# A change to a kernel

A Trainium2 kernel in raw Bass. Each change is traced through the code before it is run; then its result is given, and at the end why.

## The inputs

From the reference program:

~~~python
kernel_name = 'mk_decoder_preln_d1_seqx_r8_440bf5'
~~~

The reference program's inputs, by name, type and shape:

~~~text
x: float32 [32, 64, 512]
ctx_1024: float32 [32, 64, 128]
L0_attn_Wq_d: float32 [512, 12]
L0_attn_bq_d: float32 [12]
L0_attn_W_qk: float32 [12, 128]
L0_attn_b_qk: float32 [128]
L0_attn_Wkv_d: float32 [512, 4]
L0_attn_bkv_d: float32 [4]
L0_attn_Wv_u: float32 [4, 512]
L0_attn_bv_u: float32 [512]
L0_attn_Wo: float32 [512, 512]
L0_attn_bo: float32 [512]
L0_xattn_Wq: float32 [64, 64]
L0_xattn_Wk: float32 [64, 64]
L0_xattn_Wv: float32 [64, 64]
L0_xattn_Wskip: float32 [64, 64]
L0_ffn_lora_A: float32 [8, 16, 512]
L0_ffn_lora_B: float32 [8, 512, 16]
L0_ffn_W: float32 [512, 512]
L0_ffn_bias: float32 [512]
L0_ffn_lora_weights: float32 [8]
~~~

## The kernel

This version passes the check below. Parts that the changes do not touch are left out, as marked.

~~~python
from contextlib import ExitStack
import concourse.bass as bass
from concourse import mybir
F32 = mybir.dt.float32
BF16 = mybir.dt.bfloat16
ALU = mybir.AluOpType
ACT = mybir.ActivationFunctionType
AX_X = mybir.AxisListType.X
P = 128
B, S, D = 32, 64, 512
PAIRS = B * S // P
DC = D // P
H, LAT, QL = 32, 4, 12
HP = H // 2
HD = D // H
CD, CM = S, P
NL, RANK, ALPHA = 8, 16, 32
EPS = 1e-5
# ... lines 19 to 24 stand in the diff
def decoder(nc, io):
    x_d = io["x"].rearrange("b s d -> (b s) d")
    ctx_d = io["ctx_1024"].rearrange("b c m -> (b c) m")
    out_d = io["out"].rearrange("b s d -> (b s) d")
    es = ExitStack()
    with es:
        def sb(name, shape, dt=F32):
# ... lines 32 to 42 stand in the diff
        meanw = sb("meanw", [P, P])
        wqd = sb("wqd", [P, DC, QL])
        w13 = sb("w13", [QL + 1, P])
# ... lines 46 to 55 stand in the diff
        hmask = sb("hmask", [P, DC, H])
        vbd = sb("vbd", [P, DC, H, LAT])
# ... lines 58 to 61 left out
        mout = sb("mout", [P, D])
        cvec = sb("cvec", [P, D])
# ... lines 64 to 73 left out
        lbT = sb("lbT", [P, D])
        lw = sb("lw", [NL, 1])
        spread = sb("spread", [NL, P])
        coef = sb("coef", [P, 1])
        weff = sb("weff", [P, DC, D])
# ... lines 79 to 81 left out
        xin = two("xin", [P, D])
        st1 = sb("st1", [P, 6])
        mv1 = sb("mv1", [P, 2])
        rs1 = sb("rs1", [P, 2])
# ... lines 86 to 98 stand in the diff
        qst = two("qst", [P, H * S], BF16)
        mx0 = two("mx0", [P, 2, HP])
# ... lines 101 to 107 left out
        x1 = sb("x1", [P, D])
        st2 = sb("st2", [P, 6])
        mv2 = two("mv2", [P, 2])
        ve2 = sb("ve2", [P, 1])
        rs2 = two("rs2", [P, 1])
        x1c = two("x1c", [P, D])
        cin = two("cin", [P, CM])
# ... lines 115 to 122 stand in the diff
        pvn = sb("pvn", [P, DC, 2, CD])
        x2T = two("x2T", [P, DC, P])
# ... lines 125 to 128 left out
        x2s = sb("x2s", [P, D])
        x2b = sb("x2b", [P, D])
        y = two("y", [P, D])
        q_scr = [nc.dram_tensor(f"q_scr{u}", (2 * NPART, P, S), BF16, kind="Internal").ap() for u in range(2)]
# ... lines 133 to 142 stand in the diff
        ld_c = [sem(f"s_cin{u}") for u in range(2)]
        q_out = [sem(f"s_qout{u}") for u in range(2)]
        q_in = [sem(f"s_qin{u}") for u in range(2)]
# ... lines 146 to 166 stand in the diff
        @block.sync
        def _(sp):
            sp.dma_start(wqd[:], io["L0_attn_Wq_d"].rearrange("(c p) k -> p c k", p=P)).then_inc(s["ld_attn"], 16)
            sp.dma_start(w13[0:QL, :], io["L0_attn_W_qk"]).then_inc(s["ld_attn"], 16)
# ... lines 171 to 186 stand in the diff
                    sp.dma_start(m_scr[u], mx0T[u][:]).then_inc(m_out[u], 16)
                    sp.wait_ge(m_out[u], nth(n, 1))
                    sp.nop(nofuse=True)
                    for b in range(2):
                        sp.dma_start(qst[u][64 * b + KROWS:64 * b + KALL, :],
                                     m_scr[u].rearrange("(b a h) q -> b a (h q)", b=2, a=NPART)[b]).then_inc(m_in[u], 16)
                def p1_q(n, u):
# ... lines 194 to 200 stand in the diff
                    sp.wait_ge(q_out[u], nth(n, 1))
                    sp.nop(nofuse=True)
                    if has(n, u, 2):
                        sp.wait_ge(s["b0_1"], done(n, u, 2))
                        sp.nop(nofuse=True)
                    for b in range(2):
                        rows = q_scr[u][NPART * b:NPART * (b + 1)].rearrange("a (j h) q -> (a j) (h q)", j=LAT)
# ... lines 208 to 232 stand in the diff
        @block.gpsimd
        def _(pool):
            nc.gpsimd.memset(bq13[:], 1.0).then_inc(s["prep_pool"], 1)
            nc.gpsimd.memset(identf[:], 0.0)
            nc.gpsimd.memset(mhalf[:], -0.5)
# ... lines 238 to 244 stand in the diff
            for u in range(2):
# ... lines 246 to 255 stand in the diff
                                    pattern=[[-1, P]], channel_multiplier=1).then_inc(s["prep_pool"], 1)
# ... lines 257 to 266 stand in the diff
            def rstd(ve, var, out, wait_var, ve_done, rs_done, n, u):
                pool.wait_ge(s[wait_var], done(n, u))
                nc.gpsimd.tensor_tensor(ve, var, epsc[:], ALU.add).then_inc(s[ve_done], 1)
                pool.wait_ge(s[ve_done], done(n, u))
                nc.gpsimd.tensor_tensor(out, ve, mhalf[:], ALU.pow).then_inc(s[rs_done], 1)
            def step(r, n):
                def p1_rstd(n, u):
                    rstd(rs1[:, 1:2], mv1[:, 1:2], rs1[:, 0:1], "mv1", "ve1", "rs1", n, u)
                def p1_residual(n, u):
                    if not has(n, u, 1):
                        pool.wait_ge(s["cvec"], 1)
                    if has(n, u, 2):
                        pool.wait_ge(s["x1"], done(n, u, 2))
# ... lines 280 to 315 stand in the diff
                    nc.gpsimd.tensor_tensor(parts[0], x, one, ALU.mult).then_inc(s[h], 1)
                    pool.wait_ge(s[h], done(n, u))
                    nc.gpsimd.tensor_tensor(rest, x, parts[0], ALU.subtract).then_inc(s[rr], 1)
# ... lines 319 to 322 left out
                def p2_split(n, u):
                    if has(n, u, 1):
                        pool.wait_ge(s["mT0"], done(n, u, 1))
                    split(mx0[u][:], ones[:, 0:2 * HP].rearrange("p (b h) -> p b h", b=2), [mp0[:, :, k, :] for k in range(NPART)], mr0[:],
                          ("mx0_0", "mx0_1"), "mh0", "mm0", "mr0", "ml0", n, u)
                def p3_rstd(n, u):
                    if has(n, u, 2):
                        pool.wait_ge(s["rmat"], done(n, u, 2))
                        pool.wait_ge(s["g"], done(n, u, 2))
# ... lines 332 to 339 stand in the diff
                    rstd(ve3[:], mv3[:, 1:2], rs3[:], "mv3", "ve3", "rs3", n, u)
                def p5_bias(n, u):
                    pool.wait_ge(s["x2s"], done(n, u))
# ... lines 343 to 364 stand in the diff
        @block.scalar
        def _(act):
            act.dma_start(wvu[:], io["L0_attn_Wv_u"]).then_inc(s["ld_vo"], 16)
# ... lines 368 to 379 left out
            act.dma_start(lw[:], io["L0_ffn_lora_weights"].rearrange("(n a) -> n a", a=1)).then_inc(s["ld_ffn"], 16)
            act.dma_start(fbias[:], io["L0_ffn_bias"].rearrange("(a n) -> a n", a=1).broadcast_to([P, D])).then_inc(s["ld_ffn"], 16)
            act.wait_ge(s["wqdT_ps"], 1)
# ... lines 383 to 392 stand in the diff
                nc.scalar.copy(kq[q_, q_], M[2][q_, 0:64])
                nc.scalar.copy(wvbd[q_, q_], M[2][q_, 64:128])
                fin = nc.scalar.copy(wsbd[q_, q_], M[2][q_, 128:192])
            fin.then_inc(s["xw"], 1)
            act.wait_ge(s["mout_ps"], 1)
            nc.scalar.copy(mout[:], M[3][:]).then_inc(s["mout"], 1)
            for k in range(DC):
# ... lines 400 to 420 stand in the diff
                        act.wait_ge(s["b0_1"], done(n, u, 2))
                    nc.scalar.copy(cst[u][:], M[0][:].bitcast(BF16)[:, 0:P]).then_inc(s["cst"], 1)
                def p2_max(n, u):
                    act.wait_ge(s["mT0"], done(n, u))
                    if has(n, u, 2):
                        act.wait_ge(m_out[u], nth(n - 1, 1))
                    nc.scalar.copy(mx0T[u][:], M[1][:].bitcast(BF16)[0:2 * NPART * HP, 0:P]).then_inc(s["mx0T"], 1)
                def p3_exp(n, u, k):
                    act.wait_ge(s[f"b0_{k}"], done(n, u))
                    if has(n, u, 1):
                        act.wait_ge(s["pv0"], done(n, u, 1))
                    nc.scalar.activation(p0[:, k * WIDE:(k + 1) * WIDE], W[k][:], ACT.Exp,
                                         scale=float(LAT) ** -0.5).then_inc(s[f"e0_{k}"], 1)
                def p3_ctx(n, u):
                    act.wait_ge(s["ctxTb"], done(n, u))
                    if has(n, u, 1):
                        act.wait_ge(s["o"], done(n, u, 1))
                    nc.scalar.copy(ctxT[0:64, :], M[1][0:64, 0:P]).then_inc(s["ctx_lo"], 1)
                    nc.scalar.copy(ctxT[64:128, :], M[2][64:128, 0:P]).then_inc(s["ctx_hi"], 1)
# ... lines 440 to 448 left out
                def p4_exp(n, u):
                    act.wait_ge(s["xb"], done(n, u))
                    if has(n, u, 1):
                        act.wait_ge(s["pv1"], done(n, u, 1))
                    nc.scalar.activation(pt[:].rearrange("p b n -> p (b n)"), W[1][:], ACT.Exp,
                                         scale=float(CD) ** -0.5).then_inc(s["e1"], 1)
                def p5_x2(n, u):
                    act.wait_ge(s["x2"], done(n, u))
                    act.wait_ge(s["st3"], done(n, u))
# ... lines 458 to 493 stand in the diff
                ins = nc.vector.tensor_tensor(vbd[:, c], hmask[:, c].unsqueeze(2).broadcast_to([P, H, LAT]),
                                              wvuT[:, c].unsqueeze(1).broadcast_to([P, H, LAT]), ALU.mult)
            ins.then_inc(s["vbd"], 1)
            dve.wait_ge(s["coef"], 1)
            dve.wait_ge(s["lbT_ps"], 1)
            nc.vector.tensor_scalar(lbT[:], W[0][:, 0:D], coef[:], None, ALU.mult).then_inc(s["lbT"], 1)
            dve.wait_ge(s["cvec_ps"], 1)
            nc.vector.tensor_tensor(cvec[:], W[0][:, 512:1024], bo[:], ALU.add).then_inc(s["cvec"], 1)
# ... lines 502 to 504 left out
                nc.vector.tensor_tensor(weff[:, k], M[k % 2][:], weff[:, k], ALU.add).then_inc(s["weff"], 1)
            dve.wait_ge(s["wmean_ps"], 1)
            for k in range(DC):
                nc.vector.tensor_tensor(weff[:, k], weff[:, k], M[2][:], ALU.subtract).then_inc(s["wcen"], 1)
            def step(r, n):
                def p1_norm(n, u):
# ... lines 511 to 514 left out
                    nc.vector.bn_aggr(mv1[:], st1[:]).then_inc(s["mv1"], 1)
                def p1_xn(n, u):
                    dve.wait_ge(s["rs1"], done(n, u))
# ... lines 518 to 523 stand in the diff
                        dve.wait_ge(s["ml0"], done(n, u, 2))
                    nc.vector.tensor_reduce(mx0[u][:, b, :], W[b][:].rearrange("p (h k) -> p h k", k=S), AX_X, ALU.max)\
                        .then_inc(s[f"mx0_{b}"], 1)
                def p3_ctx(n, u):
# ... lines 528 to 535 left out
                def p3_x1(n, u):
                    dve.wait_ge(s["o"], done(n, u))
                    dve.wait_ge(s["x0b"], done(n, u))
                    nc.vector.tensor_tensor(x1[:], M[2][:], x0b[u][:], ALU.add).then_inc(s["x1"], 1)
# ... lines 540 to 550 left out
                    nc.vector.tensor_scalar(x1c[u][:], x1[:], mv2[u][:, 0:1], None, ALU.subtract).then_inc(s["x1c"], 1)
                def p4_max(n, u):
                    dve.wait_ge(s["xa"], done(n, u))
                    if has(n, u, 1):
# ... lines 555 to 560 stand in the diff
                        dve.wait_ge(s["skip"], done(n, u, 1))
                    nc.vector.scalar_tensor_tensor(rmat[:], wsbd[:], rs2[u][:], identf[:], ALU.mult, ALU.add).then_inc(s["rmat"], 1)
                def p4_x2(n, u):
# ... lines 564 to 577 left out
                def p5_stats(n, u):
# ... lines 579 to 585 left out
                def p5_y(n, u):
                    dve.wait_ge(s["ffn"], done(n, u))
                    dve.wait_ge(s["rs3"], done(n, u))
                    dve.wait_ge(s["x2b"], done(n, u))
# ... lines 590 to 617 stand in the diff
            mm = nc.tensor.matmul
            tr = nc.tensor.transpose
            pe.wait_ge(s["prep_pool"], 4)
# ... lines 621 to 625 left out
            pe.wait_ge(s["ld_ffn"], 128)
            for c in range(DC):
                ins = tr(M[1][:, c * LAT:(c + 1) * LAT], wvu[:, c * P:(c + 1) * P], identf[0:LAT, 0:LAT])
# ... lines 629 to 635 stand in the diff
                ins = mm(M[0][:, c * P:(c + 1) * P], wqdT[:, c * P:(c + 1) * P], w13p[0:QL, :], start=True, stop=True)
            ins.then_inc(s["wqc_ps"], 1)
            pe.wait_ge(s["ld_x"], 112)
# ... lines 639 to 665 left out
            ins.then_inc(s["wmean_ps"], 1)
            pe.wait_ge(s["wcen"], DC)
# ... lines 668 to 674 stand in the diff
                    ins.then_inc(s["xT"], 1)
# ... lines 676 to 688 stand in the diff
                        pe.wait_ge(s["pvn" if b == 0 else "e1"], done(n, u, 3))
                    elif has(n, u, 2):
# ... lines 691 to 695 left out
                    rows = slice(64 * b, 64 * b + KROWS)
# ... lines 697 to 700 left out
                def p2_maxT(n, u):
# ... lines 702 to 742 left out
                def p3_out(n, u):
                    pe.wait_ge(s["ctx_lo"], done(n, u))
                    pe.wait_ge(s["ctx_hi"], done(n, u))
                    mm(M[2][:], ctxT[:], mout[:], start=True, stop=True).then_inc(s["o"], 1)
                def p4_gv(n, u):
                    pe.wait_ge(s["x1"], done(n, u))
                    pe.wait_ge(ld_c[u], nth(n, 1))
                    mm(M[2][:, 0:CM], kq[:], cin[u][:], start=True, stop=True)
                    mm(M[2][:, CM:CM + P], cin[u][:], wvbd[:], start=True, stop=True).then_inc(s["gv"], 1)
                def p4_a(n, u):
# ... lines 753 to 758 left out
                    for b in range(2):
                        rows = slice(64 * b, 64 * b + 64)
                        for c in range(DC):
                            col = b * 512 + c * P
                            ins = mm(W[0][:, col:col + P], x1c[u][rows, c * P:(c + 1) * P], g[rows, :], start=True, stop=True)
                    ins.then_inc(s["xa"], 1)
                def p4_b(n, u):
                    if not last(n, u):
                        pe.wait_ge(s["e0_1"], done(n, u, -1))
                    else:
# ... lines 769 to 783 stand in the diff
                    pe.wait_ge(s["rmat"], done(n, u))
                    for c in range(DC):
                        ins = mm(M[3][:, c * P:(c + 1) * P], x1c[u][:, c * P:(c + 1) * P], rmat[:], start=True, stop=True)
                    ins.then_inc(s["skip"], 1)
                def p4_values(n, u):
# ... lines 789 to 791 left out
                    for b in range(2):
                        for c in range(DC):
                            col = b * 512 + c * (CD + 1)
                            ins = mm(W[0][:, col:col + CD + 1], pt[:, b, c * P:(c + 1) * P], v65[u][:, b, :], start=True, stop=True)
                    ins.then_inc(s["pv1"], 1)
                def p5_x2(n, u):
                    pe.wait_ge(s["x2T"], done(n, u))
# ... lines 799 to 843 stand in the diff
        "L0_xattn_Wv", "L0_xattn_Wskip", "L0_ffn_lora_A", "L0_ffn_lora_B", "L0_ffn_W", "L0_ffn_bias",
        "L0_ffn_lora_weights"]
def kernel(**inputs):
# ... lines 847 to 851 left out
    arrays, io = {}, {}
    for name in _INS:
        a = _np.ascontiguousarray(inputs[name])
        arrays[f"in_{name}"] = a
        io[name] = nc.dram_tensor(f"in_{name}", a.shape, _mybir.dt.from_np(a.dtype), kind="ExternalInput").ap()
# ... lines 857 to 860 left out
~~~

## The check

Each version is built for the chip and then run in the instruction-level simulator with its race detector on. The run must end, and the outputs must be finite and agree with the reference within bounds. A version can fail by a data race, a semaphore race, a deadlock, NaN or inf, wrong values, a read of memory that it has not written, or a refusal by the build. The simulator fills memory that was never written with NaN and refuses most reads of bytes that still belong to an earlier tile. The race detector takes semaphore waits and drains, with what follows from them, as order. Queue order serves between TensorE's matmuls and transposes, except in the row-tile case below; on another engine it does not order a compute instruction's write after an earlier compute instruction's read, whatever the distance. It also counts as data races, when nothing orders them, two engines on one PSUM bank and 32-partition quadrant, reads included; two matmuls from different row tiles of one tiling mode into one bank and quadrant; and two Pool instructions in which different Q7 cores both read or both write the same 16 partitions, the cores being counted from each operand's start partition. A wait on an engine's compute instruction covers its earlier compute instructions. Most reads of SBUF or PSUM bytes last written under another tensor's name are refused, padding included.

## Change 1, to the kernel above

~~~diff
--- before.py
+++ after.py
@@ -19,6 +19,7 @@
 NPART = 3
 KROWS = NPART * NPART * LAT
 KALL = KROWS + NPART
+MROWS = DC * 2 * NPART
 WIDE = 2 * 512
 def done(n, u, back=0):
     return 2 * n + (u + 1 - back)
@@ -32,11 +33,14 @@
             return es.enter_context(nc.sbuf_tensor(name, shape, dt))
         def sem(name):
             return es.enter_context(nc.semaphore(name))
+        cmask = sb("cmask", [MROWS, DC, P])
+        bsel4 = sb("bsel4", [MROWS, DC, 2])
+        nsel = sb("nsel", [MROWS, 2])
+        nselb = sb("nselb", [MROWS, 2], BF16)
         identf = sb("identf", [P, P])
         ident = sb("ident", [P, P], BF16)
-        negid = sb("negid", [P, P], BF16)
         half36 = sb("half36", [P, 2, KROWS], BF16)
-        half5 = sb("half5", [P, 2, LAT + 1])
+        half5 = sb("half5", [P, 2, LAT])
         mhalf = sb("mhalf", [P, 1])
         epsc = sb("epsc", [P, 1])
         ones = sb("ones", [P, P])
@@ -46,10 +50,8 @@
         w13p = sb("w13p", [QL + 1, P])
         bq13 = sb("bq13", [QL + 1, 1])
         wqdT = sb("wqdT", [QL, D])
-        wqc = sb("wqc", [P, DC, P])
-        bqc = sb("bqc", [P, 1])
-        wkv = sb("wkv", [P, DC, LAT])
-        bkv = sb("bkv", [P, LAT])
+        wqc = sb("wqc", [P, DC, P + LAT])
+        bqc = sb("bqc", [P, P + LAT])
         wvu = sb("wvu", [LAT, D])
         vT = sb("vT", [P, DC * LAT + DC])
         wvuT = vT[:, 0:DC * LAT].rearrange("p (c j) -> p c j", j=LAT)
@@ -86,13 +88,10 @@
         xn = two("xn", [P, D])
         x0b = two("x0b", [P, D])
         xnT = sb("xnT", [P, DC, P])
-        q32 = sb("q32", [P, P])
-        qr = sb("qr", [P, 2, S])
+        qc = sb("qc", [P, P + LAT])
+        qr = sb("qr", [P, P + LAT])
+        qcp = sb("qcp", [P, NPART, P + LAT], BF16)
         qpart = two("qpart", [P, 2, NPART, S], BF16)
-        c32 = sb("c32", [P, LAT])
-        c5 = sb("c5", [P, LAT + 1])
-        cr = sb("cr", [P, LAT])
-        cs = sb("cs", [P, NPART, NPART, LAT], BF16)
         ctile = two("ctile", [P, 2, S], BF16)
         cbd = two("cbd", [P, 2, LAT + 1])
         cst = two("cst", [P, P], BF16)
@@ -115,8 +114,9 @@
         g = sb("g", [P, CM])
         v65 = two("v65", [P, 2, CD + 1])
         mx1 = sb("mx1", [P, 2, DC])
-        mr1 = sb("mr1", [P, 2, DC])
-        mp1 = sb("mp1", [P, NPART, 2, DC], BF16)
+        mr1 = sb("mr1", [P, DC, 2])
+        mp1 = sb("mp1", [P, DC, 2, NPART], BF16)
+        mexp = sb("mexp", [MROWS, DC, P], BF16)
         pt = sb("pt", [P, 2, D])
         rmat = sb("rmat", [P, P])
         rden1 = sb("rden1", [P, 2, DC])
@@ -133,10 +133,10 @@
         m_scr = [nc.dram_tensor(f"m_scr{u}", (2 * NPART * HP, P), BF16, kind="Internal").ap() for u in range(2)]
         W = [es.enter_context(nc.psum_tensor(f"wide{k}", [P, WIDE], F32)) for k in range(2)]
         M = [es.enter_context(nc.psum_tensor(f"bank{k}", [P, 512], F32)) for k in range(4)]
-        names = """ld_attn ld_vo ld_x ld_ffn prep_pool wqdT_ps wvuT_ps cols_ps wqc_ps xw_ps lbT_ps mout_ps w13p halves cvec_ps wT_ps lora_ps wmean_ps wqdT wvuT coef wqc xw mout wT vbd lbT cvec weff wcen
-        st1 mv1 ve1 rs1 xn xT xnT x0b qc q32 qh c32 qr qm ql c5 ch cr cm cl cbd ctile cstT cst
+        names = """ld_attn ld_vo ld_x ld_ffn prep_pool wqdT_ps wvuT_ps cols_ps wqc_ps xw_ps lbT_ps mout_ps w13p halves bsel4 nsel nselb cvec_ps wT_ps lora_ps wmean_ps wqdT wvuT coef wqc xw mout wT vbd lbT cvec weff wcen
+        st1 mv1 ve1 rs1 xn xT xnT x0b qc_ps qc qh qr qm ql cbd ctile qT qpart cstT cst
         a0_0 a0_1 mx0_0 mx0_1 mh0 mr0 mm0 ml0 mT0 mx0T b0_0 b0_1 e0_0 e0_1 pv0 rden0 ctxn ctxTa ctxTb ctx_lo ctx_hi
-        o x1 st2 mv2 ve2 rs2 x1c gv g v xa mx1 mh1 mr1 mm1 ml1 xb e1 rmat skip pv1 rden1 pvn x2T
+        o x1 st2 mv2 ve2 rs2 x1c gv g v xa mx1 mh1 mr1 mm1 ml1 mT1 mexp xb e1 rmat skip pv1 rden1 pvn x2T
         x2 st3 mv3 ve3 rs3 x2s ffn x2b y"""
         s = {n: sem("s_" + n) for n in names.split()}
         ld_x = [sem(f"s_xin{u}") for u in range(2)]
@@ -146,21 +146,22 @@
         m_out = [sem(f"s_mout{u}") for u in range(2)]
         m_in = [sem(f"s_min{u}") for u in range(2)]
         y_out = [sem(f"s_stored{u}") for u in range(2)]
-        steps = PAIRS + 4
+        PHASES = 6
+        FIRST = PHASES + 2
         def run(eng, step):
             def pairs(i):
-                return [(i - k) // 2 if 0 <= i - k < PAIRS else None for k in range(5)]
-            for i in range(6):
+                return [(i - k) // 2 if 0 <= i - k < PAIRS else None for k in range(PHASES)]
+            for i in range(FIRST):
                 step(i % 2, pairs(i))
-            with eng.Fori(3, PAIRS // 2) as j:
+            with eng.Fori(FIRST // 2, PAIRS // 2) as j:
                 for r in range(2):
-                    step(r, [j + (r - k) // 2 if (r - k) // 2 else j for k in range(5)])
-            for i in range(PAIRS, steps):
+                    step(r, [j + (r - k) // 2 if (r - k) // 2 else j for k in range(PHASES)])
+            for i in range(PAIRS, PAIRS + PHASES - 1):
                 step(i % 2, pairs(i))
         def has(n, u, back):
             return not isinstance(n, int) or 2 * n + u >= back
-        def last(n, u):
-            return isinstance(n, int) and 2 * n + u == PAIRS - 1
+        def last(n, u, ahead=1):
+            return isinstance(n, int) and 2 * n + u + ahead >= PAIRS
         def nth(n, k):
             return n * (16 * k) + 16 * k
         block = es.enter_context(nc.Block())
@@ -171,16 +172,9 @@
             sp.dma_start(w13[QL:QL + 1, :], io["L0_attn_b_qk"].rearrange("(a n) -> a n", a=1)).then_inc(s["ld_attn"], 16)
             sp.wait_ge(s["prep_pool"], 1)
             sp.dma_start(bq13[0:QL, :], io["L0_attn_bq_d"].rearrange("(n a) -> n a", a=1)).then_inc(s["ld_attn"], 16)
-            sp.dma_start(wkv[:], io["L0_attn_Wkv_d"].rearrange("(c p) k -> p c k", p=P)).then_inc(s["ld_attn"], 16)
-            sp.dma_start(bkv[:], io["L0_attn_bkv_d"].rearrange("(a n) -> a n", a=1).broadcast_to([P, LAT])).then_inc(s["ld_attn"], 16)
+            sp.dma_start(wqc[:, :, P:P + LAT], io["L0_attn_Wkv_d"].rearrange("(c p) k -> p c k", p=P)).then_inc(s["ld_attn"], 16)
+            sp.dma_start(bqc[:, P:P + LAT], io["L0_attn_bkv_d"].rearrange("(a n) -> a n", a=1).broadcast_to([P, LAT])).then_inc(s["ld_attn"], 16)
             def step(r, n):
-                def p1_load(n, u):
-                    if has(n, u, 2):
-                        sp.wait_ge(s["xn"], done(n, u, 2))
-                        sp.nop(nofuse=True)
-                        sp.wait_ge(s["x0b"], done(n, u, 2))
-                        sp.nop(nofuse=True)
-                    sp.dma_start(xin[u][:], x_d[bass.ds((n * 2 + u) * P, P), :]).then_inc(ld_x[u], 16)
                 def p2_max(n, u):
                     sp.wait_ge(s["mx0T"], done(n, u))
                     sp.nop(nofuse=True)
@@ -194,7 +188,7 @@
                     if has(n, u, 2):
                         sp.wait_ge(q_in[u], nth(n - 1, 6))
                         sp.nop(nofuse=True)
-                    sp.wait_ge(s["ql"], done(n, u))
+                    sp.wait_ge(s["qpart"], done(n, u))
                     sp.nop(nofuse=True)
                     sp.dma_start(q_scr[u].rearrange("k p q -> p k q"),
                                  qpart[u][:].rearrange("p b a q -> p (b a) q")).then_inc(q_out[u], 16)
@@ -208,25 +202,16 @@
                         for part in range(NPART):
                             r0 = 64 * b + part * NPART * LAT
                             sp.dma_start(qst[u][r0:r0 + NPART * LAT, :], rows).then_inc(q_in[u], 16)
-                def p4_load(n, u):
-                    if has(n, u, 2):
-                        sp.wait_ge(s["gv"], done(n, u, 2))
-                        sp.nop(nofuse=True)
-                    sp.dma_start(cin[u][:], ctx_d[bass.ds((n * 2 + u) * P, P), :]).then_inc(ld_c[u], 16)
                 def p5_store(n, u):
                     sp.wait_ge(s["y"], done(n, u))
                     sp.nop(nofuse=True)
                     sp.dma_start(out_d[bass.ds((n * 2 + u) * P, P), :], y[u][:]).then_inc(y_out[u], 16)
-                if n[0] is not None:
-                    p1_load(n[0], r)
                 if n[2] is not None:
-                    p4_load(n[2], r)
-                if n[1] is not None:
-                    p2_max(n[1], 1 - r)
-                if n[0] is not None:
-                    p1_q(n[0], r)
-                if n[4] is not None:
-                    p5_store(n[4], r)
+                    p2_max(n[2], r)
+                if n[1] is not None:
+                    p1_q(n[1], 1 - r)
+                if n[5] is not None:
+                    p5_store(n[5], 1 - r)
             run(sp, step)
             for u in range(2):
                 sp.wait_ge(y_out[u], nth(PAIRS // 2 - 1, 1))
@@ -238,7 +223,6 @@
             nc.gpsimd.memset(epsc[:], EPS)
             nc.gpsimd.memset(ones[:], 1.0)
             nc.gpsimd.memset(meanw[:], 1.0 / D)
-            nc.gpsimd.memset(c5[:], 1.0)
             for t_ in (half36, half5, kq, wvbd, wsbd):
                 nc.gpsimd.memset(t_[:], 0.0)
             nc.gpsimd.memset(spread[:], 1.0)
@@ -246,10 +230,17 @@
                 nc.gpsimd.memset(ctile[u][:], 0.0)
                 nc.gpsimd.memset(qst[u][:], 0.0)
                 nc.gpsimd.memset(v65[u][:], 1.0)
+                nc.gpsimd.memset(cbd[u][:], 0.0)
+            nc.gpsimd.memset(cmask[:], 1.0)
+            nc.gpsimd.memset(bsel4[:], 1.0)
             nc.gpsimd.memset(hmask[:], 1.0).then_inc(s["prep_pool"], 1)
             pool.wait_ge(s["prep_pool"], 2)
             nc.gpsimd.affine_select(out=hmask[:], in_=hmask[:], compare_op=ALU.is_ge, fill=0.0, base=0,
                                     pattern=[[P, DC], [-HD, 2], [-2 * HD, HP]], channel_multiplier=1)
+            nc.gpsimd.affine_select(out=cmask[:], in_=cmask[:], compare_op=ALU.is_ge, fill=0.0, base=0,
+                                    pattern=[[-2 * NPART, DC], [0, P]], channel_multiplier=1)
+            nc.gpsimd.affine_select(out=bsel4[:], in_=bsel4[:], compare_op=ALU.is_ge, fill=0.0, base=0,
+                                    pattern=[[-2 * NPART, DC], [-NPART, 2]], channel_multiplier=1)
             nc.gpsimd.affine_select(out=spread[:], in_=spread[:], compare_op=ALU.is_ge, fill=0.0, base=0,
                                     pattern=[[1, P]], channel_multiplier=-RANK)
             nc.gpsimd.affine_select(out=identf[:], in_=identf[:], compare_op=ALU.not_equal, fill=1.0, base=0,
@@ -257,10 +248,13 @@
             pool.wait_ge(s["prep_pool"], 3)
             nc.gpsimd.affine_select(out=hmask[:], in_=hmask[:], compare_op=ALU.is_ge, fill=0.0, base=HD - 1,
                                     pattern=[[-P, DC], [HD, 2], [2 * HD, HP]], channel_multiplier=-1)
+            nc.gpsimd.affine_select(out=cmask[:], in_=cmask[:], compare_op=ALU.is_ge, fill=0.0, base=2 * NPART - 1,
+                                    pattern=[[2 * NPART, DC], [0, P]], channel_multiplier=-1)
+            nc.gpsimd.affine_select(out=bsel4[:], in_=bsel4[:], compare_op=ALU.is_ge, fill=0.0, base=NPART - 1,
+                                    pattern=[[2 * NPART, DC], [NPART, 2]], channel_multiplier=-1).then_inc(s["bsel4"], 1)
             nc.gpsimd.affine_select(out=spread[:], in_=spread[:], compare_op=ALU.is_ge, fill=0.0, base=RANK - 1,
                                     pattern=[[-1, P]], channel_multiplier=RANK)
-            nc.gpsimd.tensor_copy(ident[:], identf[:])
-            nc.gpsimd.tensor_scalar(negid[:], identf[:], -1.0, 0.0, ALU.mult, ALU.add).then_inc(s["prep_pool"], 1)
+            nc.gpsimd.tensor_copy(ident[:], identf[:]).then_inc(s["prep_pool"], 1)
             pool.wait_ge(s["ld_attn"], 96)
             nc.gpsimd.tensor_copy(w13p[:].rearrange("c (j h) -> c j h", j=LAT),
                                   w13[:].rearrange("c (h j) -> c j h", j=LAT)).then_inc(s["w13p"], 1)
@@ -280,36 +274,28 @@
                     pool.wait_ge(ld_x[u], nth(n, 1))
                     nc.gpsimd.tensor_tensor(x0b[u][:], xin[u][:], cvec[:], ALU.add).then_inc(s["x0b"], 1)
                 def p1_q(n, u):
+                    one = ones[:, 0:1].broadcast_to([P, P + LAT])
                     pool.wait_ge(s["qh"], done(n, u))
-                    nc.gpsimd.tensor_tensor(qr[:], q32[:].rearrange("p (b q) -> p b q", b=2), qpart[u][:, :, 0, :], ALU.subtract).then_inc(s["qr"], 1)
+                    if has(n, u, 1):
+                        pool.wait_ge(s["qT"], done(n, u, 1))
+                    nc.gpsimd.tensor_tensor(qr[:], qc[:], qcp[:, 0, :], ALU.subtract).then_inc(s["qr"], 1)
+                    if has(n, u, 2):
+                        pool.wait_ge(s["pv0"], done(n, u, 2))
+                    nc.gpsimd.tensor_tensor(cbd[u][:, :, 0:LAT], qc[:, P:P + LAT].unsqueeze(1).broadcast_to([P, 2, LAT]),
+                                            half5[:], ALU.mult).then_inc(s["cbd"], 1)
                     pool.wait_ge(s["qr"], done(n, u))
-                    nc.gpsimd.tensor_tensor(qpart[u][:, :, 1, :], qr[:], ones[:].rearrange("p (b q) -> p b q", b=2), ALU.mult).then_inc(s["qm"], 1)
+                    nc.gpsimd.tensor_tensor(qcp[:, 1, :], qr[:], one, ALU.mult).then_inc(s["qm"], 1)
                     pool.wait_ge(s["qm"], done(n, u))
-                    nc.gpsimd.tensor_tensor(qpart[u][:, :, 2, :], qr[:], qpart[u][:, :, 1, :], ALU.subtract).then_inc(s["ql"], 1)
-                def p1_c(n, u):
-                    pool.wait_ge(s["c32"], done(n, u))
-                    nc.gpsimd.tensor_tensor(c5[:, 0:LAT], c32[:], bkv[:], ALU.add).then_inc(s["c5"], 1)
-                    pool.wait_ge(s["c5"], done(n, u))
-                    c_all = c5[:, 0:LAT].unsqueeze(1).broadcast_to([P, NPART, LAT])
-                    r_all = cr[:].unsqueeze(1).broadcast_to([P, NPART, LAT])
-                    ones12 = ones[:, 0:NPART * LAT].rearrange("p (a j) -> p a j", j=LAT)
-                    nc.gpsimd.tensor_tensor(cs[:, 0], c_all, ones12, ALU.mult).then_inc(s["ch"], 1)
-                    if has(n, u, 2):
-                        pool.wait_ge(s["pv0"], done(n, u, 2))
-                    nc.gpsimd.tensor_tensor(cbd[u][:], c5[:].unsqueeze(1).broadcast_to([P, 2, LAT + 1]),
-                                            half5[:], ALU.mult).then_inc(s["cbd"], 1)
-                    pool.wait_ge(s["ch"], done(n, u))
-                    nc.gpsimd.tensor_tensor(cr[:], c5[:, 0:LAT], cs[:, 0, 0], ALU.subtract).then_inc(s["cr"], 1)
-                    pool.wait_ge(s["cr"], done(n, u))
-                    nc.gpsimd.tensor_tensor(cs[:, 1], r_all, ones12, ALU.mult).then_inc(s["cm"], 1)
-                    pool.wait_ge(s["cm"], done(n, u))
-                    nc.gpsimd.tensor_tensor(cs[:, 2], r_all, cs[:, 1], ALU.subtract).then_inc(s["cl"], 1)
-                    pool.wait_ge(s["cl"], done(n, u))
+                    nc.gpsimd.tensor_tensor(qcp[:, 2, :], qr[:], qcp[:, 1, :], ALU.subtract).then_inc(s["ql"], 1)
                     if has(n, u, 2):
                         pool.wait_ge(s["cstT"], done(n, u, 2))
-                    nc.gpsimd.tensor_tensor(ctile[u][:, :, 0:KROWS],
-                                            cs[:].rearrange("p b a j -> p (b a j)").unsqueeze(1).broadcast_to([P, 2, KROWS]),
-                                            half36[:], ALU.mult).then_inc(s["ctile"], 1)
+                    pool.wait_ge(s["ql"], done(n, u))
+                    for b in range(2):
+                        ins = nc.gpsimd.tensor_tensor(
+                            ctile[u][:, b, 0:KROWS].rearrange("p (k a j) -> p k a j", k=NPART, a=NPART),
+                            qcp[:, :, P:P + LAT].unsqueeze(2).broadcast_to([P, NPART, NPART, LAT]),
+                            half36[:, b, :].rearrange("p (k a j) -> p k a j", k=NPART, a=NPART), ALU.mult)
+                    ins.then_inc(s["ctile"], 1)
                 def split(x, one, parts, rest, sx, h, mid, rr, low, n, u):
                     for k in sx:
                         pool.wait_ge(s[k], done(n, u))
@@ -332,8 +318,9 @@
                     rstd(ve2[:], mv2[u][:, 1:2], rs2[u][:], "mv2", "ve2", "rs2", n, u)
                 def p4_split(n, u):
                     if has(n, u, 1):
-                        pool.wait_ge(s["xb"], done(n, u, 1))
-                    split(mx1[:], ones[:, 0:2 * DC].rearrange("p (b c) -> p b c", b=2), [mp1[:, k] for k in range(NPART)], mr1[:], ("mx1",), "mh1", "mm1", "mr1", "ml1", n, u)
+                        pool.wait_ge(s["mT1"], done(n, u, 1))
+                    split(mx1[:].rearrange("p b c -> p c b"), ones[:, 0:2 * DC].rearrange("p (c b) -> p c b", b=2),
+                          [mp1[:, :, :, k] for k in range(NPART)], mr1[:], ("mx1",), "mh1", "mm1", "mr1", "ml1", n, u)
                 def p5_rstd(n, u):
                     if has(n, u, 1):
                         pool.wait_ge(s["y"], done(n, u, 1))
@@ -343,22 +330,22 @@
                     if has(n, u, 1):
                         pool.wait_ge(s["y"], done(n, u, 1))
                     nc.gpsimd.tensor_tensor(x2b[:], x2s[:], fbias[:], ALU.add).then_inc(s["x2b"], 1)
+                if n[2] is not None:
+                    p2_split(n[2], r)
+                if n[1] is not None:
+                    p1_q(n[1], 1 - r)
+                if n[5] is not None:
+                    p5_rstd(n[5], 1 - r)
+                if n[5] is not None:
+                    p5_bias(n[5], 1 - r)
                 if n[0] is not None:
                     p1_rstd(n[0], r)
-                if n[1] is not None:
-                    p2_split(n[1], 1 - r)
-                if n[4] is not None:
-                    p5_rstd(n[4], r)
-                    p5_bias(n[4], r)
-                if n[0] is not None:
-                    p1_q(n[0], r)
-                    p1_c(n[0], r)
-                if n[3] is not None:
-                    p4_split(n[3], 1 - r)
-                if n[0] is not None:
-                    p1_residual(n[0], r)
-                if n[2] is not None:
-                    p3_rstd(n[2], r)
+                if n[4] is not None:
+                    p4_split(n[4], r)
+                if n[1] is not None:
+                    p1_residual(n[1], 1 - r)
+                if n[3] is not None:
+                    p3_rstd(n[3], 1 - r)
             pool.wait_ge(s["halves"], 1)
             pool.wait_ge(s["ld_ffn"], 16 * 8)
             run(pool, step)
@@ -383,10 +370,10 @@
             nc.scalar.copy(wqdT[:], M[0][0:QL, :]).then_inc(s["wqdT"], 1)
             act.wait_ge(s["cols_ps"], 1)
             nc.scalar.copy(vT[:], M[1][:, 0:DC * LAT + DC]).then_inc(s["wvuT"], 1)
-            nc.scalar.copy(bqc[:], M[1][:, 32:33])
+            nc.scalar.copy(bqc[:, 0:P], M[1][:, 128:128 + P])
             nc.scalar.mul(coef[:], M[1][:, 33:34], float(ALPHA) / RANK).then_inc(s["coef"], 1)
             act.wait_ge(s["wqc_ps"], 1)
-            nc.scalar.copy(wqc[:].rearrange("p c n -> p (c n)"), M[0][:]).then_inc(s["wqc"], 1)
+            nc.scalar.copy(wqc[:, :, 0:P], M[0][:].rearrange("p (c n) -> p c n", c=DC)).then_inc(s["wqc"], 1)
             act.wait_ge(s["xw_ps"], 1)
             for b in range(2):
                 q_ = slice(64 * b, 64 * b + 64)
@@ -400,21 +387,36 @@
                 act.wait_ge(s["wT_ps"], k + 1)
                 nc.scalar.copy(weff[:, k], W[k // 2][:, (k % 2) * 512:(k % 2) * 512 + 512]).then_inc(s["wT"], 1)
             def step(r, n):
+                def p1_load(n, u):
+                    if has(n, u, 2):
+                        act.wait_ge(s["xn"], done(n, u, 2))
+                        act.nop(nofuse=True)
+                        act.wait_ge(s["x0b"], done(n, u, 2))
+                        act.nop(nofuse=True)
+                    act.dma_start(xin[u][:], x_d[bass.ds((n * 2 + u) * P, P), :]).then_inc(ld_x[u], 16)
+                def p4_load(n, u):
+                    if has(n, u, 2):
+                        act.wait_ge(s["gv"], done(n, u, 2))
+                        act.nop(nofuse=True)
+                    act.dma_start(cin[u][:], ctx_d[bass.ds((n * 2 + u) * P, P), :]).then_inc(ld_c[u], 16)
                 def p1_xT(n, u):
                     act.wait_ge(s["xT"], done(n, u))
                     if has(n, u, 1):
-                        act.wait_ge(s["qc"], done(n, u, 1))
+                        act.wait_ge(s["qc_ps"], done(n, u, 1))
                     nc.scalar.copy(xnT[:].rearrange("p c t -> p (c t)"), M[0][:]).then_inc(s["xnT"], 1)
                 def p1_q(n, u):
                     act.wait_ge(s["qc"], done(n, u))
                     if has(n, u, 1):
-                        act.wait_ge(s["qr"], done(n, u, 1))
-                        act.wait_ge(s["c5"], done(n, u, 1))
-                    nc.scalar.activation(q32[:], M[0][:, 0:P], ACT.Identity, bias=bqc[:]).then_inc(s["q32"], 1)
+                        act.wait_ge(s["qT"], done(n, u, 1))
+                        act.wait_ge(s["ctile"], done(n, u, 1))
+                    nc.scalar.copy(qcp[:, 0, :], qc[:]).then_inc(s["qh"], 1)
+                def p1_qT(n, u):
+                    act.wait_ge(s["cstT"], done(n, u))
                     if has(n, u, 2):
                         act.wait_ge(q_out[u], nth(n - 1, 1))
-                    nc.scalar.activation(qpart[u][:, :, 0, :], M[0][:, 0:P].rearrange("p (b q) -> p b q", b=2), ACT.Identity, bias=bqc[:]).then_inc(s["qh"], 1)
-                    nc.scalar.copy(c32[:], M[0][:, P:P + LAT]).then_inc(s["c32"], 1)
+                    nc.scalar.copy(qpart[u][:].rearrange("p b a q -> p a b q"),
+                                   M[0][:].bitcast(BF16)[:, P:P + NPART * P].rearrange("p (a b q) -> p a b q", a=NPART, b=2))\
+                        .then_inc(s["qpart"], 1)
                 def p1_c(n, u):
                     act.wait_ge(s["cstT"], done(n, u))
                     if has(n, u, 2):
@@ -458,36 +460,48 @@
                     if has(n, u, 1):
                         act.wait_ge(s["x2b"], done(n, u, 1))
                     nc.scalar.activation(x2s[:], M[3][:], ACT.Identity, bias=mv2[u][:, 0:1]).then_inc(s["x2s"], 1)
-                if n[3] is not None:
-                    p4_gv(n[3], 1 - r)
                 if n[0] is not None:
-                    p1_xT(n[0], r)
-                if n[4] is not None:
-                    p5_x2(n[4], r)
+                    p1_load(n[0], r)
+                if n[3] is not None:
+                    p4_load(n[3], 1 - r)
+                if n[1] is not None:
+                    p1_xT(n[1], 1 - r)
+                if n[4] is not None:
+                    p4_gv(n[4], r)
+                if n[3] is not None:
+                    p3_exp(n[3], 1 - r, 0)
+                if n[1] is not None:
+                    p1_q(n[1], 1 - r)
+                if n[5] is not None:
+                    p5_x2(n[5], 1 - r)
+                if n[3] is not None:
+                    p3_exp(n[3], 1 - r, 1)
                 if n[2] is not None:
-                    p3_exp(n[2], r, 0)
-                if n[0] is not None:
-                    p1_q(n[0], r)
-                if n[2] is not None:
-                    p3_exp(n[2], r, 1)
-                if n[1] is not None:
-                    p2_max(n[1], 1 - r)
-                if n[0] is not None:
-                    p1_c(n[0], r)
-                if n[2] is not None:
-                    p3_ctx(n[2], r)
-                if n[3] is not None:
-                    p4_exp(n[3], 1 - r)
+                    p2_max(n[2], r)
+                if n[1] is not None:
+                    p1_qT(n[1], 1 - r)
+                if n[1] is not None:
+                    p1_c(n[1], 1 - r)
+                if n[3] is not None:
+                    p3_ctx(n[3], 1 - r)
+                if n[4] is not None:
+                    p4_exp(n[4], r)
             run(act, step)
         @block.vector
         def _(dve):
             dve.wait_ge(s["prep_pool"], 2)
             for b in range(2):
+                for u in range(2):
+                    nc.vector.memset(cbd[u][64 * b:64 * b + 64, b, LAT:LAT + 1], 1.0)
                 nc.vector.memset(half36[64 * b:64 * b + 64, b, :], 1.0)
                 nc.vector.memset(half5[64 * b:64 * b + 64, b, :], 1.0)
                 for u in range(2):
                     ins = nc.vector.memset(ctile[u][64 * b:64 * b + 64, b, KROWS:KALL], -1.0)
             ins.then_inc(s["halves"], 1)
+            dve.wait_ge(s["bsel4"], 1)
+            nc.vector.tensor_reduce(nsel[:], bsel4[:].rearrange("p c b -> p b c"), AX_X, ALU.add).then_inc(s["nsel"], 1)
+            dve.wait_ge(s["nsel"], 1)
+            nc.vector.tensor_scalar(nselb[:], nsel[:], -1.0, None, ALU.mult).then_inc(s["nselb"], 1)
             dve.wait_ge(s["wvuT"], 1)
             dve.wait_ge(s["prep_pool"], 4)
             for c in range(DC):
@@ -518,6 +532,13 @@
                     if has(n, u, 2):
                         dve.wait_ge(s["xT"], done(n, u, 2))
                     nc.vector.tensor_scalar(xn[u][:], xin[u][:], mv1[:, 0:1], rs1[:, 0:1], ALU.subtract, ALU.mult).then_inc(s["xn"], 1)
+                def p1_qc(n, u):
+                    dve.wait_ge(s["qc_ps"], done(n, u))
+                    if has(n, u, 1):
+                        dve.wait_ge(s["qr"], done(n, u, 1))
+                        dve.wait_ge(s["cbd"], done(n, u, 1))
+                        dve.wait_ge(s["qh"], done(n, u, 1))
+                    nc.vector.tensor_tensor(qc[:], M[0][:, 0:P + LAT], bqc[:], ALU.add).then_inc(s["qc"], 1)
                 def p2_max(n, u, b):
                     dve.wait_ge(s[f"a0_{b}"], done(n, u))
                     if has(n, u, 2):
@@ -555,6 +576,12 @@
                         dve.wait_ge(s["ml1"], done(n, u, 1))
                     nc.vector.tensor_reduce(mx1[:].rearrange("p b c -> p (b c)"), W[0][:].rearrange("p (c m) -> p c m", m=CM),
                                             AX_X, ALU.max).then_inc(s["mx1"], 1)
+                def p4_expand(n, u):
+                    dve.wait_ge(s["mT1"], done(n, u))
+                    if has(n, u, 1):
+                        dve.wait_ge(s["xb"], done(n, u, 1))
+                    nc.vector.tensor_tensor(mexp[:], M[0][:].bitcast(BF16)[0:MROWS, 0:P].unsqueeze(1).broadcast_to([MROWS, DC, P]),
+                                            cmask[:], ALU.mult).then_inc(s["mexp"], 1)
                 def p4_rmat(n, u):
                     dve.wait_ge(s["rs2"], done(n, u))
                     if has(n, u, 1):
@@ -590,28 +617,32 @@
                     if has(n, u, 2):
                         dve.wait_ge(y_out[u], nth(n - 1, 1))
                     nc.vector.scalar_tensor_tensor(y[u][:], M[3][:], rs3[:], x2b[:], ALU.mult, ALU.add).then_inc(s["y"], 1)
-                if n[3] is not None:
-                    p4_rmat(n[3], 1 - r)
+                if n[2] is not None:
+                    p2_max(n[2], r, 0)
+                if n[2] is not None:
+                    p2_max(n[2], r, 1)
+                if n[1] is not None:
+                    p1_qc(n[1], 1 - r)
+                if n[5] is not None:
+                    p5_stats(n[5], 1 - r)
                 if n[0] is not None:
                     p1_norm(n[0], r)
-                if n[1] is not None:
-                    p2_max(n[1], 1 - r, 0)
+                if n[4] is not None:
+                    p4_max(n[4], r)
+                if n[3] is not None:
+                    p3_ctx(n[3], 1 - r)
                 if n[0] is not None:
                     p1_xn(n[0], r)
-                if n[1] is not None:
-                    p2_max(n[1], 1 - r, 1)
-                if n[4] is not None:
-                    p5_stats(n[4], r)
-                if n[2] is not None:
-                    p3_ctx(n[2], r)
-                if n[4] is not None:
-                    p5_y(n[4], r)
-                if n[3] is not None:
-                    p4_max(n[3], 1 - r)
-                if n[2] is not None:
-                    p3_x1(n[2], r)
-                if n[3] is not None:
-                    p4_x2(n[3], 1 - r)
+                if n[4] is not None:
+                    p4_expand(n[4], r)
+                if n[5] is not None:
+                    p5_y(n[5], 1 - r)
+                if n[3] is not None:
+                    p3_x1(n[3], 1 - r)
+                if n[4] is not None:
+                    p4_rmat(n[4], r)
+                if n[4] is not None:
+                    p4_x2(n[4], r)
             run(dve, step)
         @block.tensor
         def _(pe):
@@ -629,7 +660,7 @@
             ins = tr(M[1][:, DC * LAT:DC * LAT + DC], bvr[:], identf[0:DC, 0:DC])
             ins.then_inc(s["wvuT_ps"], 1)
             pe.wait_ge(s["w13p"], 1)
-            mm(M[1][:, 32:33], w13p[:], bq13[:], start=True, stop=True)
+            mm(M[1][:, 128:128 + P], bq13[:].broadcast_to([QL + 1, P]), w13p[:], start=True, stop=True)
             mm(M[1][:, 33:34], spread[:], lw[:], start=True, stop=True).then_inc(s["cols_ps"], 1)
             pe.wait_ge(s["wqdT"], 1)
             for c in range(DC):
@@ -668,7 +699,9 @@
             def step(r, n):
                 def p1_xT(n, u):
                     pe.wait_ge(s["xn"], done(n, u))
-                    if has(n, u, 1):
+                    if has(n, u, 4):
+                        pe.wait_ge(s["mexp"], done(n, u, 4))
+                    elif has(n, u, 1):
                         pe.wait_ge(s["cst"], done(n, u, 1))
                     for c in range(DC):
                         ins = tr(M[0][:, c * P:(c + 1) * P], xn[u][:, c * P:(c + 1) * P], identf[:])
@@ -676,13 +709,14 @@
                 def p1_qc(n, u):
                     pe.wait_ge(s["xnT"], done(n, u))
                     for c in range(DC):
-                        mm(M[0][:, 0:P], wqc[:, c], xnT[:, c], start=(c == 0), stop=(c == DC - 1))
-                    for c in range(DC):
-                        ins = mm(M[0][:, P:P + LAT], xnT[:, c], wkv[:, c], start=(c == 0), stop=(c == DC - 1))
-                    ins.then_inc(s["qc"], 1)
+                        ins = mm(M[0][:, 0:P + LAT], xnT[:, c], wqc[:, c], start=(c == 0), stop=(c == DC - 1))
+                    ins.then_inc(s["qc_ps"], 1)
                 def p1_cT(n, u):
+                    pe.wait_ge(s["ql"], done(n, u))
+                    for k in range(NPART):
+                        ins = tr(M[0][:].bitcast(BF16)[:, (1 + k) * P:(2 + k) * P], qcp[:, k, 0:P], ident[:])
+                    ins.then_inc(s["qT"], 1)
                     pe.wait_ge(s["ctile"], done(n, u))
-                    pe.wait_ge(s["c32"], done(n, u))
                     tr(M[0][:].bitcast(BF16)[:, 0:P], ctile[u][:].rearrange("p b k -> p (b k)"), ident[:]).then_inc(s["cstT"], 1)
                 def p2_scores(n, u, b):
                     if has(n, u, 3):
@@ -769,15 +803,19 @@
                         pe.wait_ge(s["e1"], done(n, u, 1))
                     for b in range(2):
                         rows = slice(64 * b, 64 * b + 64)
-                        mm(W[1][:, b * 512:(b + 1) * 512], g[rows, :], x1c[u][rows, :], start=True, stop=False, skip_group_check=True)
+                        mm(W[1][:, b * 512:(b + 1) * 512], g[rows, :], x1c[u][rows, :], start=True, stop=False)
+                    pe.wait_ge(s["mexp"], done(n, u))
+                    for b in range(2):
+                        ins = mm(W[1][:, b * 512:(b + 1) * 512], nselb[:, b:b + 1].broadcast_to([MROWS, P]),
+                                 mexp[:].rearrange("p c n -> p (c n)"), start=False, stop=True)
+                    ins.then_inc(s["xb"], 1)
+                def p4_maxT(n, u):
+                    if not last(n, u, 3):
+                        pe.wait_ge(s["cst"], done(n, u, -3))
+                    else:
+                        pe.wait_ge(s["mexp"], done(n, u, 1))
                     pe.wait_ge(s["ml1"], done(n, u))
-                    for b in range(2):
-                        for c in range(DC):
-                            col = b * 512 + c * P
-                            for k in range(NPART):
-                                ins = mm(W[1][:, col:col + P], mp1[:, k, b, c:c + 1].broadcast_to([P, P]), negid[:],
-                                         start=False, stop=(k == NPART - 1), skip_group_check=True)
-                    ins.then_inc(s["xb"], 1)
+                    tr(M[0][:].bitcast(BF16)[0:MROWS, 0:P], mp1[:].rearrange("p c b k -> p (c b k)"), ident[:]).then_inc(s["mT1"], 1)
                 def p4_skip(n, u):
                     if has(n, u, 1):
                         pe.wait_ge(s["y"], done(n, u, 1))
@@ -799,45 +837,53 @@
                     for c in range(DC):
                         ins = tr(M[3][:, c * P:(c + 1) * P], x2T[u][:, c, :], identf[:])
                     ins.then_inc(s["x2"], 1)
-                def p5_ffn(n, u):
-                    pe.wait_ge(s["x2s"], done(n, u))
-                    for c in range(DC):
+                def p5_ffn(n, u, half):
+                    if half == 0:
+                        pe.wait_ge(s["x2s"], done(n, u))
+                    for c in range(half * DC // 2, (half + 1) * DC // 2):
                         ins = mm(M[3][:], x2T[u][:, c, :], weff[:, c], start=(c == 0), stop=(c == DC - 1))
-                    ins.then_inc(s["ffn"], 1)
-                if n[3] is not None:
-                    p4_gv(n[3], 1 - r)
-                if n[1] is not None:
-                    p2_scores(n[1], 1 - r, 0)
-                    p2_scores(n[1], 1 - r, 1)
-                if n[4] is not None:
-                    p5_x2(n[4], r)
-                if n[0] is not None:
-                    p1_xT(n[0], r)
+                    if half == 1:
+                        ins.then_inc(s["ffn"], 1)
+                if n[1] is not None:
+                    p1_xT(n[1], 1 - r)
+                if n[4] is not None:
+                    p4_gv(n[4], r)
                 if n[2] is not None:
-                    p3_scores(n[2], r, 0)
-                if n[0] is not None:
-                    p1_qc(n[0], r)
+                    p2_scores(n[2], r, 0)
                 if n[2] is not None:
-                    p3_scores(n[2], r, 1)
-                if n[4] is not None:
-                    p5_ffn(n[4], r)
-                if n[1] is not None:
-                    p2_maxT(n[1], 1 - r)
+                    p2_scores(n[2], r, 1)
+                if n[1] is not None:
+                    p1_qc(n[1], 1 - r)
+                if n[5] is not None:
+                    p5_x2(n[5], 1 - r)
+                if n[3] is not None:
+                    p3_scores(n[3], 1 - r, 0)
+                if n[3] is not None:
+                    p3_scores(n[3], 1 - r, 1)
+                if n[4] is not None:
+                    p4_a(n[4], r)
                 if n[2] is not None:
-                    p3_values(n[2], r)
-                if n[3] is not None:
-                    p4_a(n[3], 1 - r)
-                if n[0] is not None:
-                    p1_cT(n[0], r)
-                if n[2] is not None:
-                    p3_ctxT(n[2], r)
-                if n[3] is not None:
-                    p4_b(n[3], 1 - r)
-                if n[2] is not None:
-                    p3_out(n[2], r)
-                if n[3] is not None:
-                    p4_skip(n[3], 1 - r)
-                    p4_values(n[3], 1 - r)
+                    p2_maxT(n[2], r)
+                if n[3] is not None:
+                    p3_values(n[3], 1 - r)
+                if n[1] is not None:
+                    p1_cT(n[1], 1 - r)
+                if n[5] is not None:
+                    p5_ffn(n[5], 1 - r, 0)
+                if n[3] is not None:
+                    p3_ctxT(n[3], 1 - r)
+                if n[4] is not None:
+                    p4_maxT(n[4], r)
+                if n[5] is not None:
+                    p5_ffn(n[5], 1 - r, 1)
+                if n[3] is not None:
+                    p3_out(n[3], 1 - r)
+                if n[4] is not None:
+                    p4_b(n[4], r)
+                if n[4] is not None:
+                    p4_skip(n[4], r)
+                if n[4] is not None:
+                    p4_values(n[4], r)
             run(pe, step)
 _INS = ["x", "ctx_1024", "L0_attn_Wq_d", "L0_attn_bq_d", "L0_attn_W_qk", "L0_attn_b_qk", "L0_attn_Wkv_d",
         "L0_attn_bkv_d", "L0_attn_Wv_u", "L0_attn_bv_u", "L0_attn_Wo", "L0_attn_bo", "L0_xattn_Wq", "L0_xattn_Wk",
~~~

### Trace

**Step 1, hunks in order.**
- Constants: `MROWS` = 4·2·3 = 24.
- Buffers: adds `cmask`, `bsel4`, `nsel`, `nselb`, `qc`, `qcp`, `mexp`; widens `wqc`, `bqc` to 132 columns; drops `negid`, `wkv`, `bkv`, `q32`, `c32`, `c5`, `cr`, `cs`; `half5` loses a column; `mp1` and `mr1` are re-laid.
- Semaphores: adds `bsel4 nsel nselb qc_ps qT qpart mT1 mexp`.
- `run`: six phases, eight unrolled steps, loop from 4; `last` gains `ahead`.
- SP: loads move to ACT; `p1_q` waits `qpart`.
- Pool: mask building, `cbd` memset, new `p1_q`, transposed `p4_split`, new order.
- ACT: loads, `qcp[:, 0]`, `p1_qT`, new order.
- DVE: `cbd` ones, `nselb`, `p1_qc`, `p4_expand`, new order.
- PE: row bias in M[1], 132-wide `p1_qc`, q transposes in M[0], `p4_maxT`, K=24 matmuls in W[1], split ffn, new order.

**Step 2, loop indices.** PAIRS is 16. Steps 0–7 are unrolled, `Fori(4, 8)` covers 8–15, and 16–20 are unrolled. At step 20 phase 5 holds pair 15. At step 8, phases 0..5 hold pairs 8..3, so `has` returning true in the loop is right for back 4 on phase 1 (pair 7) and back 3 on phase 2 (pair 6). Parity is r for even phases and 1−r for odd ones, which every dispatch line follows.

**Step 3, the masks.** `cmask` keeps p−6c ≥ 0 and 5−p+6c ≥ 0: rows 6c..6c+5. `bsel4` keeps rows 6c+3b..6c+3b+2. Both memsets precede the `hmask` memset that raises `prep_pool` to 2, and the first selects precede the `identf` select that raises it to 3, so both Pool read-after-write pairs have waits. `prep_pool` still ends at 4. The last `bsel4` select raises `bsel4`; DVE waits for it, which also covers `cmask`. `nsel` is awaited before `nselb`.

**Step 4, the ones column of `cbd`.** Could Pool's zero memset land after DVE's 1.0? The memset precedes `prep_pool` 2, which DVE awaits. In the loop Pool writes only `0:LAT`. Pool waits `halves` before `run`, so readers ordered after Pool's `cbd` see the DVE column too.

**Step 5, weights and bias.** The six SP loads still total 96 on `ld_attn`. The DMA writes `wqc[:, :, P:P + LAT]` and ACT `wqc[:, :, 0:P]`, disjoint. PE waits `w13p`, which Pool raised after 96. The bias matmul is [13,128]ᵀ×[13,128] into M[1] columns 128–255: every row carries Σ bq13·w13p, the value formerly held by partition. A later `start=True` on column 33 clears bits, not data, as the Trainium skill's PSUM page states. ACT's `bqc` copy precedes `coef`, which DVE awaits.

**Step 6, the q chain.** `p1_qc` now yields [token, 132]. DVE adds `bqc`; ACT makes `qcp[:, 0]`; Pool makes the residuals; PE transposes three parts into bf16 columns 128..511 of M[0]'s 1024. ACT's view `(a b q)` maps to `qpart[b, a, q]`, the former layout. `ctile` is (k a j) with k the part and a repeated, matching the former `cs`.
Are overwrites ordered? `qc` waits `qr`, `cbd` and `qh` of the previous pair. `qcp[:, 0]` waits `qT` and `ctile`. Pool's own rewrite of `qcp[:, 1]` after its `ctile` read needs more than queue order: it follows `qh(n)`, which ACT raised after `ctile(n-1)`. `qr` is rewritten after Pool waited the previous `ql`. `qpart` waits `q_out` of two pairs back.

**Step 7, bank M[0].** At step i: `p1_xT(i-1)`, ACT reads, `p1_qc` after `xnT`, DVE reads, `p1_cT` after `ql` (which implies `qc`), and ACT reads `qpart` and `cst` only after `cstT`, the last transpose. `p4_maxT(i-4)` waits `cst` of i−1 through `done(n, u, -3)`; DVE reads it; the next `p1_xT` waits `mexp(k-4)`, exactly the prior step's. Pair 0: count 4, pair 3, step 4. Pair 12, step 16: pair 15 exists. Pair 13: `last(…, 3)` is true, and it waits `mexp` of 12. No two engines share the bank.

**Step 8, max subtraction.** `mp1` flattens to row 6c+3b+k. `tr` gives [24,128]; `mexp[p, c, n]` keeps row p only in its chunk; column b of `nselb` is −1 on that b's rows. The sum gives −mx1[n, b, c] at column c·128+n, as the W[1] layout needs. The DVE input pair is one PSUM and one SBUF operand, output bf16 in SBUF. `mexp` waits `xb(k-1)`, `mp1` waits `mT1(k-1)`. `nselb` precedes `mexp` on DVE, so PE's wait covers it.

**Step 9, row tiles in W[1].** For b=1 the first matmul uses rows 64–127 and the second rows 0–23, in the same bank. Is that a collision? The first is a 64-row tile, the second fits a 32-row tile, so these are different tiling modes; the check counts different row tiles of one mode. The two K=24 matmuls share a tile and use separate banks. The exception on queue order across row tiles leaves some doubt, since `mexp` does not depend on the first matmul; by the stated collision rule it is not counted.
The groups cover identical whole banks, start then stop, so dropping `skip_group_check` fits.

**Step 10, deadlock.** Pool `p1_q(i-1)` waits `pv0(i-3)` in the same step. PE issues `p3_values(i-3)` before `p1_cT(i-1)`; its inputs come from ACT `p3_exp`, whose intervening `p1_q` needs DVE `qc` and last step's `ctile`, and whose `p5_x2` needs `p5_stats`. None needs Pool's blocked part; `p2_split` is earlier on Pool. `p4_maxT` needs `ml1`, which follows Pool's `p5_bias` (ACT `x2s`) and `p1_rstd` (DVE `p1_norm`, whose load heads ACT's step). `p1_residual` needs `x1(i-3)`, fed by `p3_out` after `p4_maxT`, whose split is earlier on Pool. The second ffn half precedes `p4_skip`, and DVE has `p5_y` before `p3_x1` and `p4_rmat`. No cycle appears. The waits of `p4_a` and `p3_values` are left out; that they suit `p4_a` moving ahead of `p3_values` cannot be read.

**Step 11, moved loads and lifetimes.** ACT's `p1_load(i)` waits `xn` and `x0b` of i−2, both in step i−1 or earlier; `p4_load` waits `gv` two back. Each reload follows a consumer that awaited the earlier load, so one semaphore never carries two loads in flight. `xn` for i waits `xT(i-2)`. `mv2[u]`: ACT's `x2s(i-5)` precedes `ffn`, which `p5_y` awaits before `p3_x1(i-3)` rewrites it.

**Step 12, split ffn.** Four matmuls accumulate in M[3], start at c=0 and stop at c=3; the intervening `p3_ctxT` and `p4_maxT` use other banks. Growth in SBUF is about 4 KiB against removals, and the total cannot be formed.

**Step 13, weighing.** No fault is followed to an end. The riskiest new access is the K=24 accumulation into W[1]'s second bank after the rows-64 matmul, closed by the differing tiling modes; next is M[0]'s reuse, closed by `pe.wait_ge(s["cst"], done(n, u, -3))` and `pe.wait_ge(s["mexp"], done(n, u, 4))`. A pass is forecast, with residual doubt on a data race.

Verdict before the run: it passes the check (chance of passing: 76 in 100).

### Result

The version passed the check.

## Why change 1 passed

A near version failed with a data race:

~~~text
PsumBankConflict: PSUM bank conflict (core 0): Activation READ(bank0) and the earlier PE WRITE(bank0) both use PSUM bank 4, partitions 0-31, and nothing orders them: the earlier instruction is PE instruction #66 and engine Activation is only synchronized with PE instructions through #65.
Prior Instruction I-2356 :  PE Matmult wait:S[s_ctile]>=1 out=[dt.bfloat16@bank0_set:[[1024, 128], [1, 128]]] in=[dt.bfloat16@ident_set:[[128, 128], [1, 128]], dt.bfloat16@ctile0_set:[[128, 128], [1, 128]]] start_tensor_calc=True stop_tensor_calc=True is_transpose=True tile_size=(128, 128) tile_position=(0, 0)  update:S[s_cstT]++1
[cut]
~~~

From that version to this one:

~~~diff
--- before.py
+++ after.py
@@ -343,6 +343,6 @@
                 if n[4] is not None:
                     p4_split(n[4], r)
-                if n[0] is not None:
-                    p1_residual(n[0], r)
+                if n[1] is not None:
+                    p1_residual(n[1], 1 - r)
                 if n[3] is not None:
                     p3_rstd(n[3], 1 - r)
@@ -412,5 +412,5 @@
                     nc.scalar.copy(qcp[:, 0, :], qc[:]).then_inc(s["qh"], 1)
                 def p1_qT(n, u):
-                    act.wait_ge(s["qT"], done(n, u))
+                    act.wait_ge(s["cstT"], done(n, u))
                     if has(n, u, 2):
                         act.wait_ge(q_out[u], nth(n - 1, 1))
~~~

The easiest place to break was M[0], which `p1_cT` fills in two stages. PE transposes the three `qcp` parts and raises `qT`. It then waits only for `ctile`, a Pool increment, and transposes `ctile` into columns `0:P` of the same bank. Nothing there makes PE wait for ACT's `qpart` copy out of M[0].

In the near version `p1_qT` waited `act.wait_ge(s["qT"], done(n, u))`, so that copy could read M[0] while the `ctile` transpose was writing it. The message fits: the PE write is a transpose with `wait:S[s_ctile]>=1` and `S[s_cstT]++1`. ACT was synchronized through #65, likely the last `qT` transpose, and the write is #66. The reader is likely the `qpart` copy. The columns differ, but the check counts two engines on one bank and quadrant, and the Trainium skill's PSUM page reports the same collision on trn2.

Here `act.wait_ge(s["cstT"], done(n, u))` puts the copy after the last transpose of that group. The next PE writer waits for `cst`, which ACT raises after the `qpart` copy: through step 3 that writer is `p1_xT` of the next pair, and from step 4 on it is `p4_maxT`, which waits `cst` of the pair three ahead. For the last three pairs it waits `mexp` of the previous pair.

The trace in hindsight. The forecast was right. Step 7 bears on the printed conflict: "ACT reads `qpart` and `cst` only after `cstT`, the last transpose" is a line that the near version lacked. The trace did not rank it as the riskiest access; step 13 put the K=24 accumulation first. The result settles step 9's doubt for the checker only: it raised no conflict over W[1], though step 9's tile sizes were inferred, not printed. It also settles step 12's unformed SBUF total and, for the simulator, step 10's doubt about the left-out waits of `p4_a` and `p3_values`.

To carry over. When a change puts a second group of PE writes into a PSUM bank and quadrant that another engine reads, check that the reader waits for the last write there, even at other columns, not just for the write that produced its own data, or that PE waits for the read before the second group.
